# A change to a kernel

A Trainium2 kernel in raw Bass. Each change is traced through the code before it is run; then its result is given, and at the end why.

## The inputs

From the reference program:

~~~python
kernel_name = 'mk_sandwich_d2_jaxref_r4_273b7a'
~~~

The reference program's inputs, by name, type and shape:

~~~text
L0_attn_x: float32 [8, 512, 256]
L0_attn_qkv_w: float32 [256, 768]
L0_attn_qkv_b: float32 [768]
L0_attn_rq_w: float32 [256, 64]
L0_attn_rq_b: float32 [64]
L0_attn_rkv_w: float32 [256, 128]
L0_attn_rkv_b: float32 [128]
L0_attn_rout_w: float32 [64, 256]
L0_attn_rout_b: float32 [256]
L0_attn_out_w: float32 [256, 256]
L0_attn_out_b: float32 [256]
L0_attn_gl_w: float32 [16, 1]
L0_attn_gr_w: float32 [16, 1]
L0_ffn_W1: float32 [1024, 256]
L0_ffn_b1: float32 [1024]
L0_ffn_W2: float32 [256, 1024]
L0_ffn_b2: float32 [256]
L1_attn_W_r: float32 [256, 256]
L1_attn_W_k: float32 [256, 256]
L1_attn_W_v: float32 [256, 256]
L1_attn_W_w: float32 [256, 256]
L1_attn_W_o: float32 [256, 256]
L1_attn_u: float32 [16, 16]
L1_attn_tm_r: float32 [256]
L1_attn_tm_k: float32 [256]
L1_attn_tm_v: float32 [256]
L1_attn_tm_w: float32 [256]
L1_attn_ln_w: float32 [16]
L1_attn_ln_b: float32 [16]
L1_ffn_input_ids: int32 [2, 128]
L1_ffn_gate_w: float32 [16, 256]
L1_ffn_gate_b: float32 [16]
L1_ffn_w13: float32 [16, 256, 256]
L1_ffn_w2: float32 [16, 256, 128]
L1_ffn_w13_s: float32 [256, 256]
L1_ffn_w2_s: float32 [256, 128]
~~~

## The kernel

This version passes the check below. Parts that the changes do not touch are left out, as marked.

~~~python
from contextlib import ExitStack
import concourse.bass as bass
from concourse import mybir
F32 = mybir.dt.float32
F32R = mybir.dt.float32r
BF16 = mybir.dt.bfloat16
ALU = mybir.AluOpType
ACT = mybir.ActivationFunctionType
X = mybir.AxisListType.X
P = 128
B, S, D = 8, 512, 256
NT, NK = S // P, D // P
H, HD = 16, 16
LH, LD, NLAT = 4, 64, 64
CHUNK = S // NLAT
FF = 1024
NF = FF // P
NE, TOPK, INTER = 16, 4, 128
# ... lines 19 to 25 left out
U32 = mybir.dt.uint32
I32 = mybir.dt.int32
ROW = D + 2 * NE
REGION = B * S + P
N_ROWS = NE * REGION
TILES = B * S * TOPK // P + NE
GROUP = 8
Y_RING = 8
LEAD = 4
W13, W2 = NK * 2 * INTER, D
# ... lines 36 to 41 stand in the diff
    x_in=16, var=4, rstd=4, normed=2 * NT, turned=2 * NK, evened=2 * NK, x_free=1, a_final=1, own_a=30,
    pooled=1, q_ps=2, k_ps=2, v_ps=2, rq_ps=1, rkv_ps=1, q_sb=2, k_sb=4, v_sb=2, rq_sb=1, rk_sb=1,
    lat_ps=2, lat_sub=2, lat_exp=2, lat_turned=NT, lat_probs=NT, lat_out=1, lat_normed=1, lat_nt=1, lat_nt_sb=1,
    remote_ps=1, remote=1, remote_gr=1,
    scores=N_LOC, negmax=N_LOC, probs=2 * N_LOC, p_turned=N_LOC, p_sb=N_LOC, o_quad=QUADS, o_kept=QUADS, o_turned=QUADS,
    loc=QUADS, diff=1, gate_z=1, gate_e=1, mixed=1, mixed_t=2, mixed_sb=2, out_ps=1,
    f_lo=1, h_ps=NF, g_hi=NF, g_lo=NF, f_y=NF, fy_sb=2, fy_tok=1,
    r_var=2, r_rstd=2, r_normed=NT, r_turned=NK, r_xt=NK, mix=8, proj=8, v_f=2, v_lo=1, k_f=2, dec=2, decay=1, r_f=2,
    rb=1, bonus_ps=1, bonus=1, v_bc=2 * HD, kv=2 * HD, state=2 * HD, rs=2 * HD, summed=8, o_sb=2, o_tok=1, o_diff=1, o_sq=1,
    o_var=1, o_rstd=1, o_norm=1, o_back=1, o_aff=2, y_in=1, w_ps=1, x_final=1, x_out=16, own_b=3, own_c=6, x_kept=1,
# ... lines 52 to 63 left out
STEPS_ROWS = [name for _ in range(EARLY + 1) for name in ("stat", "norm", "turn", "low_x", "route", "hidden", "place", "down")]
# ... lines 65 to 88 left out
def batches_woven(eng, order, order_end, attention_ffn, rwkv_head, rwkv_tail, expert_rows):
    weave(order, [(STEPS_A, attention_ffn(0))], [])
    with eng.Fori(1, B) as b:
        weave(order, [(STEPS_A, attention_ffn(b))], [(STEPS_HEAD, rwkv_head(b - 1)), (STEPS_TAIL, rwkv_tail(b - 1))])
    weave(order_end, [(STEPS_ROWS, expert_rows())], [(STEPS_HEAD, rwkv_head(B - 1)), (STEPS_TAIL, rwkv_tail(B - 1))])
def program(nc, t, out):
    x3 = nc.dram_tensor("x_after_rwkv", (B, S, D), F32, kind="Internal").ap()
    x_rows = nc.dram_tensor("x_rows", (N_ROWS + P, ROW), F32, kind="Internal").ap()
    y_rows = nc.dram_tensor("y_rows", (B * S * TOPK, D), F32, kind="Internal").ap()
    y_shared = nc.dram_tensor("y_shared", (B, S, D), F32, kind="Internal").ap()
    with ExitStack() as ctx:
        before = ctx.enter_context(nc.sbuf_tensor("before", [P, NE], F32))
# ... lines 101 to 107 left out
        self.eng, self.sem, self.per, self.n, self.base = eng, sem, per, 0, 0
    def start(self, b):
        self.base, self.n = b * self.per, 0
    def link(self, ins, tick=None):
# ... lines 112 to 118 left out
def mid_token_layers(nc, t, x3, x_rows, y_shared, before, rows_out, y_stored, x_stored):
    with ExitStack() as ctx:
        def sb(name, shape, dt=F32):
            return ctx.enter_context(nc.sbuf_tensor(name, shape, dt))
        score_banks = [ctx.enter_context(nc.psum_tensor(f"bank_s{i}", [P, 2, 512], F32)) for i in range(2)]
        bank = [score_banks[i // 2][:, i % 2, :] for i in range(4)] + [ctx.enter_context(nc.psum_tensor(f"bank{i}", [P, 512], F32)) for i in range(4, 8)]
        sem = {n: ctx.enter_context(nc.semaphore(n)) for n in PER if n != "x_out"}
# ... lines 126 to 135 left out
        ident = sb("ident", [P, P])
# ... lines 137 to 247 left out
        def at(b, name, k):
            return b * PER[name] + k
# ... lines 250 to 256 left out
        def _(sp):
# ... lines 258 to 297 left out
            def next_x(b):
                sp.wait_ge(sem["x_free"], at(b, "x_free", 1))
                sp.dma_start(x_new[:], rows(t["x"][bass.ds(b + 1, 1)])).then_inc(sem["x_in"], 16)
            def store(b):
                sp.wait_ge(sem["x_final"], at(b, "x_final", 1))
                sp.dma_start(rows(x3[bass.ds(b, 1)]), x_b[:]).then_inc(x_stored, 16)
# ... lines 304 to 315 left out
            sp.wait_ge(sem["a_final"], B)
# ... lines 317 to 322 left out
            sp.dma_start(e_w_raw[:, 0:W13], t["w13"][NE].rearrange("(k p) n -> p k n", p=P)).then_inc(e_loaded, 16)
            sp.dma_start(e_w_raw[:, W13:], t["w2e"][NE]).then_inc(e_loaded, 16)
            for b in range(EARLY):
                if b + 2 < EARLY:
                    sp.wait_ge(sem["normed"], after("normed", b + 1))
# ... lines 328 to 331 left out
        def _(ve):
# ... lines 333 to 569 left out
            def rwkv_tail(b):
# ... lines 571 to 596 left out
                V.tensor_tensor(r_work[:, 6:8, :], r_work[:, 4:6, :], rf, ALU.mult).then_inc(sem["y_in"], 1)
# ... lines 598 to 606 left out
            def expert_rows():
# ... lines 608 to 617 left out
                for b in range(EARLY):
# ... lines 619 to 628 left out
                    if b >= 2:
                        ve.wait_ge(rows_out[b % 2], 16 * NT * TOPK * (b // 2))
                    for i in range(NT):
                        ins = V.tensor_scalar(e_xr[b % 2][:, i, 0:D], e_x[b % 2][:, i, :], mv[:, 0, i, 0:1], rstd[:, 0, i:i + 1], ALU.subtract, ALU.mult)
                    ins.then_inc(sem["normed"], 1)
                    yield "norm"
                    if b == 0:
                        ve.wait_ge(sem["q_sb"], after("q_sb", 1))
                        V.tensor_tensor(e_w_lo, e_w_raw, e_w_hi.bitcast(F32), ALU.subtract).then_inc(sem["k_sb"], 1)
                    yield "turn"
                    for k in range(NK):
                        ve.wait_ge(sem["evened"], after("evened", NK * b + k + 1))
                        V.tensor_tensor(e_xl[:, k, :], e_xf[:, k, :], e_xh[:, k, :].bitcast(F32), ALU.subtract).then_inc(sem["f_lo"], 1)
# ... lines 642 to 657 left out
                    ve.wait_ge(sem["h_ps"], after("h_ps", 2 * b + 2))
# ... lines 659 to 681 left out
                    V.tensor_tensor(e_hl, e_hf, e_hh.bitcast(F32), ALU.subtract).then_inc(sem["f_y"], 1)
# ... lines 683 to 686 left out
        def _(gp):
            G = nc.gpsimd
            gp.wait_ge(tern_tot, 1)
            G.memset(s_buf[:, :, 0:1], 0.0).then_inc(s_zero, 1)
            gp.wait_ge(const_ready, 1)
            def root(b, side, n):
                v, r = (("var", "rstd"), ("r_var", "r_rstd"))[side]
                gp.wait_ge(sem[v], at(b, v, n))
                G.tensor_tensor(rstd[:, side], vare[:, side], mhalf[:, 0:NT], ALU.pow).then_inc(sem[r], 1)
            def attention_ffn(b):
                for name in STEPS_A:
                    if name == "norm1":
                        root(b, 0, 1)
                    if name == "scores0":
                        gp.wait_ge(sem["remote"], at(b, "remote", 1))
                        G.tensor_tensor(heads(work[:, 10:12, :]), heads(work[:, 6:8, :]), bc(glr[:, 1, :].unsqueeze(1), P, 64, HD), ALU.mult
                                        ).then_inc(sem["remote_gr"], 1)
                    if name == "gate":
                        gp.wait_ge(sem["loc"], at(b, "loc", QUADS))
                        G.tensor_tensor(work[:, 4:6, :], work[:, 0:2, :], work[:, 6:8, :], ALU.subtract).then_inc(sem["diff"], 1)
# ... lines 707 to 713 left out
            def rwkv_head(b):
                rf = r_work[:, 8:10, :]
                for name in STEPS_HEAD:
                    if name == "rnorm":
                        root(b, 1, 1)
                    if name == "scan0":
                        gp.wait_ge(s_zero, 1)
                        gp.wait_ge(sem["r_f"], at(b, "r_f", 2))
                    n = int(name[4:]) if name.startswith("scan") else -1
                    if 0 <= n < N_SCAN:
                        gp.wait_ge(sem["state"], at(b, "state", n + 1))
                        if n >= 8:
                            gp.wait_ge(sem["summed"], at(b, "summed", n // 4 - 1))
                        G.tensor_tensor(p_slot(n), s_buf[:, n % 2, 0:S], rf[:, n // HD, :], ALU.mult).then_inc(sem["rs"], 1)
                    yield name
            def rwkv_tail(b):
                for name in STEPS_TAIL:
                    if name == "o_var":
                        gp.wait_ge(sem["o_var"], at(b, "o_var", 1))
                        G.tensor_tensor(r_small[:, 4, :], r_small[:, 3, :], mhalf[:], ALU.pow).then_inc(sem["o_rstd"], 1)
# ... lines 734 to 736 left out
            def expert_rows():
                gp.wait_ge(sem["a_final"], B)
                G.iota(e_y_row, [[TOPK * P, NT], [0, NE]], base=-1, channel_multiplier=TOPK, allow_small_or_imprecise_dtypes=True)
                G.iota(e_first, [[0, NT], [REGION, NE]], base=1, channel_multiplier=0, allow_small_or_imprecise_dtypes=True).then_inc(e_const, 1)
# ... lines 741 to 744 left out
                for b in range(EARLY + 1):
                    for n, name in enumerate(STEPS_ROWS[:8]):
                        if n == 0 and b < EARLY:
                            gp.wait_ge(sem["var"], after("var", b + 1))
                            G.tensor_tensor(rstd[:, 0], vare[:, 0], mhalf[:, 0:NT], ALU.pow).then_inc(sem["rstd"], 1)
                        if b:
                            if n == 0:
                                gp.wait_ge(sem["loc"], after("loc", 2 * b))
# ... lines 753 to 756 left out
        def _(sc):
            A = nc.scalar.activation
            sc.wait_ge(const_ready, 1)
            def attention_ffn(b):
                yield "norm1"
                for k, src in enumerate((A0, A1)):
                    sc.wait_ge(sem["turned"], at(b, "turned", k + 1))
                    A(xT[:, k, :], src[:], ACT.Copy).then_inc(sem["evened"], 1)
# ... lines 765 to 781 left out
                for half in range(2):
                    for c, src in enumerate((A2, A3)):
                        i = 2 * half + c
                        sc.wait_ge(sem["lat_turned"], at(b, "lat_turned", i + 1))
                        A(work[0:NLAT, 8 + i, :], src[0:NLAT, :], ACT.Copy).then_inc(sem["lat_probs"], 1)
# ... lines 787 to 797 left out
                A(work[0:LD, 5, :], A0[0:LD, :], ACT.Copy).then_inc(sem["lat_nt_sb"], 1)
# ... lines 799 to 802 left out
                for n in range(N_LOC + 2):
                    if n > NT and n % NT == 1:
                        sc.wait_ge(sem["o_quad"], at(b, "o_quad", n // NT))
                        A(o_raw[:], A4[:], ACT.Copy).then_inc(sem["o_kept"], 1)
                        yield f"turn_o{n // NT - 1}"
                    if n < N_LOC:
                        w = 256 if n % NT == 0 else 512
                        sc.wait_ge(sem["p_turned"], at(b, "p_turned", n + 1))
                        A(pt[:, n % 2, :, 0:w], score_banks[n % 2][:, :, 0:w], ACT.Copy).then_inc(sem["p_sb"], 1)
# ... lines 812 to 817 left out
                for k, src in enumerate((A0, A1)):
                    sc.wait_ge(sem["mixed_t"], at(b, "mixed_t", k + 1))
                    A(work[:, 8 + k, :], src[:], ACT.Copy).then_inc(sem["mixed_sb"], 1)
# ... lines 821 to 824 left out
                for k, src in enumerate((A0, A1)):
                    sc.wait_ge(sem["turned"], at(b, "turned", 2 + k + 1))
                    A(hiT[:, k, :], src[:], ACT.Copy).then_inc(sem["evened"], 1)
                yield "turn2"
                for f in range(NF + 2):
                    if f < NF:
                        sc.wait_ge(sem["h_ps"], at(b, "h_ps", f + 1))
# ... lines 832 to 838 left out
                        A(g_hi[:, f % 2, :], work[:, f % 2, :], ACT.Copy).then_inc(sem["g_hi"], 1)
# ... lines 840 to 846 left out
            def rwkv_head(b):
# ... lines 848 to 851 left out
                A(x_b[:], x_tok[:], ACT.Copy).then_inc(sem["x_kept"], 1)
                yield "rnorm"
                for k in range(NK):
                    sc.wait_ge(sem["r_turned"], at(b, "r_turned", k + 1))
                    A(r_xT[:, k, 1:S + 1], RB[k][:], ACT.Copy).then_inc(sem["r_xt"], 1)
# ... lines 857 to 860 left out
                for g in range(2):
                    sc.wait_ge(sem["proj"], at(b, "proj", g + 1))
                    A(v_hi[:, g, :], RB[(2 + g) % 3][:], ACT.Copy)
                    A(vf[:, g, :], RB[(2 + g) % 3][:], ACT.Copy).then_inc(sem["v_f"], 1)
# ... lines 865 to 892 left out
            def expert_rows():
                for b in range(EARLY):
                    yield "stat"
                    if b == 0:
                        sc.wait_ge(e_loaded, 16 * 6)
                        A(e_w_hi, e_w_raw, ACT.Copy).then_inc(sem["q_sb"], 1)
                    yield "norm"
                    for k, src in enumerate((A0, A1)):
                        sc.wait_ge(sem["turned"], after("turned", NK * b + k + 1))
                        A(e_xh[:, k, :], src[:], ACT.Copy)
                        A(e_xf[:, k, :], src[:], ACT.Copy).then_inc(sem["evened"], 1)
# ... lines 904 to 907 left out
                    sc.wait_ge(sem["h_ps"], after("h_ps", 2 * b + 1))
                    A(e_sg, A2[:], ACT.Silu).then_inc(sem["lat_sub"], 1)
                    yield "route"
                    sc.wait_ge(sem["g_lo"], after("g_lo", b + 1))
                    A(e_hh, e_hf, ACT.Copy).then_inc(sem["g_hi"], 1)
# ... lines 913 to 916 left out
                    for j, src in enumerate((A0, A1)):
                        sc.wait_ge(sem["out_ps"], after("out_ps", 2 * b + j + 1))
                        A(e_y[b % 2][:, 2 * j:2 * j + 2, :], src[:].rearrange("p (a d) -> p a d", d=D), ACT.Copy).then_inc(sem["fy_sb"], 1)
# ... lines 920 to 923 left out
        def _(pe):
# ... lines 925 to 951 left out
            def attention_ffn(b):
# ... lines 953 to 1112 left out
                def up(f):
# ... lines 1114 to 1119 left out
                    ins.then_inc(sem["h_ps"], 1)
# ... lines 1121 to 1206 left out
            def rwkv_tail(b):
# ... lines 1208 to 1227 left out
                pe.wait_ge(sem["y_in"], at(b, "y_in", 1))
# ... lines 1229 to 1231 left out
            def expert_rows():
                for b in range(EARLY):
                    yield "stat"
                    yield "norm"
                    pe.wait_ge(sem["normed"], after("normed", b + 1))
# ... lines 1237 to 1252 left out
                    for half, dst in enumerate((A2, A3)):
# ... lines 1254 to 1257 left out
                        ins.then_inc(sem["h_ps"], 1)
# ... lines 1259 to 1284 left out
def expert_layer(nc, t, x3, x_rows, y_rows, y_shared, before, rows_out, y_stored, x_stored, out):
    with ExitStack() as ctx:
        def sb(name, shape, dt=F32):
            return ctx.enter_context(nc.sbuf_tensor(name, shape, dt))
        def semaphores(name, n):
            return [ctx.enter_context(nc.semaphore(f"m_{name}{i}")) for i in range(n)]
        bank = [ctx.enter_context(nc.psum_tensor(f"mbank{i}", [P, 512], F32)) for i in range(8)]
        sem = {n: ctx.enter_context(nc.semaphore("m_" + n)) for n in (*PER2, *PER4)}
        loaded = ctx.enter_context(nc.semaphore("m_loaded"))
        w_loaded = semaphores("w_loaded", W_RING)
        xs_in = semaphores("xs_in", GROUP // 2)
        ys_out = semaphores("ys_out", Y_RING)
# ... lines 1297 to 1304 left out
        ident = sb("m_ident", [P, P])
# ... lines 1306 to 1316 left out
        LATE = B - EARLY
# ... lines 1318 to 1324 left out
        biased = sb("biased", [P, NT, NE + TOPK])
        rest = sb("rest", [P, NT, NE + TOPK])
# ... lines 1327 to 1336 left out
        slot = sb("m_slot", [P, 2, NT, TOPK], U32)
# ... lines 1338 to 1344 left out
        x_all = sb("m_x_all", [P, B, NT, D])
        x_tok = [x_all[:, b] for b in range(EARLY, B)]
        xr = [sb(f"m_xr{i}", [P, NT, ROW]) for i in range(2)]
        xh = sb("m_xh", [P, NK, S], F32R)
        xl = sb("m_xl", [P, NK, S], F32R)
        xf = sb("m_xf", [P, NK, S])
        more = xf[:].rearrange("p k s -> p (k s)")[:, 0:NE * 32].rearrange("p (e n) -> p e n", n=32)
        sg_hf = sb("sg_hf", [P, 2, S])
        sg, hf = sg_hf[:, 0, :], sg_hf[:, 1, :]
# ... lines 1354 to 1365 stand in the diff
                 sg_hf[:].rearrange("p a s -> p (a s)")]
        slots = y_sh[LATE:] + [w.rearrange("p (a d) -> p a d", d=D) for w in whole]
        early_y, n_ahead = slots[:EARLY], len(slots) - 3
        y_sh = early_y + late_y
        y_total = [xs[:, NT * i:NT * i + NT, 0:D] for i in range(2)]
        end_mv = sb("m_end_mv", [P, 2, NT, 2])
# ... lines 1372 to 1377 stand in the diff
            return b * PER2[name] + k
        def bc(ap, *shape):
            return ap.broadcast_to(shape)
        N_LOAD = 6
# ... lines 1382 to 1390 left out
        def _(sp):
            def load_late_x(b):
                if EARLY + b == B - 1:
                    sp.wait_ge(x_stored, 16 * B)
# ... lines 1395 to 1397 left out
            sp.dma_start(ident[:], t["c_ident"]).then_inc(loaded, 16)
# ... lines 1399 to 1407 left out
            def load_weights(n):
                if n >= W_RING:
                    sp.wait_ge(w_split, n - W_RING + 1)
                sp.dma_start(w_raw[:, n % W_RING, 0:W13], t["w13"][EXPERTS[n]].rearrange("(k p) n -> p k n", p=P)).then_inc(w_loaded[n % W_RING], 16)
                sp.dma_start(w_raw[:, n % W_RING, W13:], t["w2e"][EXPERTS[n]]).then_inc(w_loaded[n % W_RING], 16)
            sp.wait_ge(x_stored, 16 * B)
            for par in range(2):
                sp.wait_ge(rows_out[par], 16 * NT * TOPK * len(range(par, EARLY, 2)))
# ... lines 1416 to 1421 left out
            end = table_row(mybir.EngineType.SP, 3, slice(0, NE // 2), N_ROWS - P)
            for e in range(NE // 2):
                sp.dma_start(x_rows[bass.ds(end[e], P)], xs[:, GROUP - 1, :]).then_inc(rows_empty, 16)
            sp.dma_start(x_rows[N_ROWS:N_ROWS + P], xs[:, GROUP - 1, :]).then_inc(rows_empty, 16)
            base = table_row(mybir.EngineType.SP, 1, slice(LEAD, LEAD + GROUP), N_ROWS // P)
            for par in range(2):
                sp.wait_ge(rows_out[par], 16 * NT * TOPK * len(range(par, B, 2)))
            sp.wait_ge(rows_empty, 16 * (NE + 1))
            for u in range(GROUP):
                sp.dma_start(xs[:, u, :], x_rows[bass.ds(base[u] * P, P)]).then_inc(xs_in[u // 2], 16)
            for g in range(1, N_GROUPS):
# ... lines 1433 to 1435 left out
                    sp.wait_ge(w_split, NX)
                if g <= n_ahead:
                    sp.dma_start(y_sh[g - 1], rows(y_shared[g - 1:g])).then_inc(x_in[0], 16)
                base = table_row(mybir.EngineType.SP, 1, slice(g * GROUP + LEAD, g * GROUP + LEAD + GROUP), N_ROWS // P)
# ... lines 1440 to 1448 stand in the diff
            for u in range(Y_RING):
                sp.wait_ge(ys_out[u], 16 * TILES // Y_RING)
            for b in range(2):
                load_y(b)
# ... lines 1453 to 1456 left out
            for b in range(Y4_RING, B):
                sp.wait_ge(sem["y_sum"], b - Y4_RING + 1)
                load_y(b)
            for b in range(B):
                sp.wait_ge(sem["x_final"], b + 1)
                sp.dma_start(rows(out[b:b + 1]), x_all[:, b]).then_inc(sem["x_out"], 16)
            sp.wait_ge(sem["x_out"], B * 16)
        @block.vector
        def _(ve):
# ... lines 1466 to 1479 left out
            V.memset(xs[:, GROUP - 1, 0:D + NE], 0.0)
            V.memset(xs[:, GROUP - 1, D + NE:ROW], 1.0)
# ... lines 1482 to 1486 left out
            own.link(V.tensor_tensor(tri[:], tri[:], ident[:], ALU.subtract))
            V.tensor_scalar(tri[:], tri[:], 0.0, None, ALU.max).then_inc(const_ready, 1)
            def weights_low(n):
                ve.wait_ge(w_hi_made, n + 1)
                c = EXPERTS[n] * WE
                V.tensor_tensor(w_lo[:, c:c + WE], w_raw[:, n % W_RING, :], w_hi[:, c:c + WE].bitcast(F32), ALU.subtract).then_inc(w_split, 1)
            def norm(b):
                ve.wait_ge(sem["rstd"], b + 1)
                if b >= 2:
                    ve.wait_ge(rows_out[(EARLY + b) % 2], 16 * NT * TOPK * ((EARLY + b) // 2))
                for i in range(NT):
                    ins = V.tensor_scalar(xr[b % 2][:, i, 0:D], x_tok[b][:, i, :], mv[:, i, 0:1], rstd[:, i:i + 1], ALU.subtract, ALU.mult)
                ins.then_inc(sem["normed"], 1)
            def x_low(b, k):
                ve.wait_ge(sem["x_f"], at(b, "x_f", k + 1))
                V.tensor_tensor(xl[:, k, :], xf[:, k, :], xh[:, k, :].bitcast(F32), ALU.subtract).then_inc(sem["x_lo"], 1)
# ... lines 1503 to 1521 left out
            def place_rows(b):
# ... lines 1523 to 1525 left out
                own.link(V.tensor_tensor(key[:], bank[7][:, 0:NT * NE].rearrange("p (a e) -> p a e", e=NE), first_row[:], ALU.add))
                own.link(V.tensor_tensor(key[:], key[:], mask[:], ALU.mult))
                V.tensor_tensor(before[:], before[:], batch_sum[:], ALU.add)
                V.tensor_scalar(y_row[:], y_row[:], float(S * TOPK), None, ALU.add)
# ... lines 1530 to 1532 left out
                own.link(V.tensor_scalar(slot[:, b % 2], place[:, :, 0:TOPK], -1.0, None, ALU.add))
                V.memset(said[:, 1:2], 0.0).then_inc(sem["routed"], 1)
            def hidden(b):
                ve.wait_ge(sem["silu"], at(b, "silu", 1))
                ve.wait_ge(sem["gate_up_ps"], at(b, "gate_up_ps", 2))
                V.tensor_tensor(hf, sg, bank[1][:], ALU.mult).then_inc(sem["h_f"], 1)
            def low(b):
                ve.wait_ge(sem["h_hi"], at(b, "h_hi", 1))
                V.tensor_tensor(hl[:], hf, hh[:].bitcast(F32), ALU.subtract).then_inc(sem["h_lo"], 1)
# ... lines 1542 to 1562 left out
            V.scalar_tensor_tensor(table[0:1, 3, 0:NE], bank[7][0:1, 128:128 + NE], -1.0, first_row[0:1, 0, :], ALU.add, ALU.add)
            own.link(V.tensor_tensor(more, bc(bank[7][:, 128:128 + NE].unsqueeze(2), P, NE, 32), steps[:], ALU.is_gt))
            own.link(V.tensor_reduce(tiles[:, 0, :], more, X, ALU.add))
            own.link(V.tensor_tensor_scan(tiles[:, 1, :], tiles[:, 2, :], tiles[:, 0, :], 0.0, ALU.mult, ALU.add))
            for c in range(2):
# ... lines 1568 to 1571 left out
                own.link(V.tensor_tensor(lists[:, c, 3:4], position[:, c:c + 1], lists[:, c, 3:4], ALU.subtract))
                own.link(V.scalar_tensor_tensor(lists[:, c, 1:2], lists[:, c, 0:1], float(REGION // P), lists[:, c, 3:4], ALU.mult, ALU.add))
                V.tensor_scalar(lists[:, c, 1:2], lists[:, c, 1:2], float(N_ROWS // P), None, ALU.min)
                own.link(V.tensor_scalar(lists[:, c, 0:1], lists[:, c, 0:1], float(NE - 1), None, ALU.min))
                own.link(V.tensor_scalar(lists[:, c, 2:3], lists[:, c, 0:1], float(WE), None, ALU.mult))
            V.memset(said[:, 3:4], 0.0).then_inc(const_ready, 1)
            ve.wait_ge(sem["place_ps"], LATE + 2)
# ... lines 1579 to 1621 stand in the diff
                    ve.wait_ge(sem["x_final"], b - 1)
                if b == 0:
                    ve.wait_ge(x_in[0], 16 * (len(range(0, LATE, 2)) + EARLY + n_ahead))
                if b == n_ahead:
                    ve.wait_ge(x_in[1], 16 * (len(range(1, LATE, 2)) + EARLY - n_ahead))
                for h in range(2):
                    ins = V.tensor_tensor(y_total[b % 2][:, 2 * h:2 * h + 2, :], bank[2 * (b % 4) + h][:].rearrange("p (a d) -> p a d", d=D), y_sh[b][:, 2 * h:2 * h + 2, :], ALU.add)
                ins.then_inc(sem["y_odd"], 1)
# ... lines 1630 to 1643 left out
            for b in range(B + 1):
# ... lines 1645 to 1648 left out
                if b < B:
                    end_sum(b)
            end_add(B - 1)
        @block.gpsimd
        def _(gp):
            G = nc.gpsimd
            gp.wait_ge(loaded, 16 * N_LOAD)
            G.iota(position[:], [[P, 2]], base=0, channel_multiplier=1, allow_small_or_imprecise_dtypes=True)
            G.iota(y_row[:], [[TOPK * P, NT], [0, NE]], base=EARLY * S * TOPK - 1, channel_multiplier=TOPK, allow_small_or_imprecise_dtypes=True)
            G.iota(first_row[:], [[0, NT], [REGION, NE]], base=1, channel_multiplier=0, allow_small_or_imprecise_dtypes=True)
            G.iota(steps[:], [[0, NE], [P, 32]], base=0, channel_multiplier=0, allow_small_or_imprecise_dtypes=True).then_inc(const_ready, 1)
            def root(n):
                gp.wait_ge(sem["var"], n + 1)
                G.tensor_tensor(rstd[:], vare[:], mhalf[:], ALU.pow).then_inc(sem["rstd"], 1)
            def rows_to_experts(b):
                gp.wait_ge(sem["routed"], at(b, "routed", 2))
                for i in range(NT):
                    for k in range(TOPK):
                        G.indirect_dma_start(x_rows, bass.IndirectOffsetOnAxis(slot[:, b % 2, i, k:k + 1], 0), xr[b % 2][:, i, :], None
                                             ).then_inc(rows_out[(EARLY + b) % 2], 16)
            root(0)
            for b in range(LATE):
# ... lines 1671 to 1682 stand in the diff
            for b in range(B):
                end_root(b)
        @block.scalar
        def _(sc):
            A = nc.scalar.activation
            def weights_high(n):
                sc.wait_ge(w_loaded[n % W_RING], 32 * (n // W_RING + 1))
                c = EXPERTS[n] * WE
                A(w_hi[:, c:c + WE], w_raw[:, n % W_RING, :], ACT.Copy).then_inc(w_hi_made, 1)
            def x_parts(b, k):
                sc.wait_ge(sem["turned"], at(b, "turned", k + 1))
                A(xh[:, k, :], bank[5 + k][:], ACT.Copy)
                A(xf[:, k, :], bank[5 + k][:], ACT.Copy).then_inc(sem["x_f"], 1)
            def route_exp(b):
                sc.wait_ge(sem["route_ps"], at(b, "route_ps", 1))
                A(re_[:], bank[4][:, 0:NT * NE], ACT.Exp, scale=-1.0).then_inc(sem["route_e"], 1)
            def silu(b):
                sc.wait_ge(sem["gate_up_ps"], at(b, "gate_up_ps", 1))
                A(sg, bank[0][:], ACT.Silu).then_inc(sem["silu"], 1)
            def high(b):
                sc.wait_ge(sem["h_f"], at(b, "h_f", 1))
                A(hh[:], hf, ACT.Copy).then_inc(sem["h_hi"], 1)
            def y_keep(b):
                for j in range(2):
                    sc.wait_ge(sem["y_ps"], at(b, "y_ps", j + 1))
                    A(y_sh[EARLY + b][:, 2 * j:2 * j + 2, :].rearrange("p a d -> p (a d)"), bank[2 + j][:], ACT.Copy).then_inc(sem["y_kept"], 1)
# ... lines 1709 to 1716 left out
            for b in range(LATE):
                silu(b)
# ... lines 1719 to 1725 left out
                y_keep(b)
                if b + 1 < LATE:
                    route_exp(b + 1)
            sc.wait_ge(list_ready, 1)
# ... lines 1730 to 1763 stand in the diff
                    ins = A(y_total[b % 2][:, i, :], y_total[b % 2][:, i, :], ACT.Identity, bias=end_mean[:, b % 2, i:i + 1], scale=end_rstd[:, b % 2, i:i + 1])
                ins.then_inc(sem["y_normed"], 1)
        @block.tensor
        def _(pe):
            T = nc.tensor
            def turn_x(b, k):
                pe.wait_ge(sem["normed"], at(b, "normed", 1))
                for i in range(NT):
                    ins = T.transpose(bank[5 + k][:, i * P:(i + 1) * P], xr[b % 2][:, i, k * P:(k + 1) * P], ident[:])
                ins.then_inc(sem["turned"], 1)
            def route(b):
                pe.wait_ge(sem["x_f"], at(b, "x_f", NK))
                for i in range(NT):
                    for k in range(NK):
                        ins = T.matmul(bank[4][:, i * NE:(i + 1) * NE], xf[:, k, i * P:(i + 1) * P], gate_w[:, k, :],
                                       start=k == 0, stop=k == NK - 1)
                ins.then_inc(sem["route_ps"], 1)
            def count_rows(b):
                pe.wait_ge(sem["routed"], at(b, "routed", 1))
                o = bank[7]
# ... lines 1784 to 1788 left out
            def product(o, w_cols, m_hi, m_lo, first, last):
                c = EXPERTS[0] * WE + w_cols
                terms = ((w_hi, m_hi), (w_hi, m_lo), (w_lo, m_hi))
                for n, (w, m) in enumerate(terms):
                    ins = T.matmul(o, w[:, c:c + P], m, start=first and n == 0, stop=last and n == 2)
                return ins
            def gate_up(b):
                pe.wait_ge(sem["x_lo"], at(b, "x_lo", NK))
                for half in range(2):
                    for k in range(NK):
                        ins = product(bank[half][:], k * 2 * INTER + half * INTER, xh[:, k, :], xl[:, k, :], k == 0, k == NK - 1)
                    ins.then_inc(sem["gate_up_ps"], 1)
            def down(b):
                pe.wait_ge(sem["h_lo"], at(b, "h_lo", 1))
                if b:
                    pe.wait_ge(sem["y_kept"], at(b, "y_kept", 0))
                c = EXPERTS[0] * WE + W13
                for i in range(NT):
                    o = bank[2 + i // 2][:, (i % 2) * D:(i % 2) * D + D]
                    terms = ((hh, w_hi), (hl, w_hi), (hh, w_lo))
                    for n, (h, w) in enumerate(terms):
                        ins = T.matmul(o, h[:, i * P:(i + 1) * P], w[:, c:c + W2], start=n == 0, stop=n == 2)
                    if i % 2:
                        ins.then_inc(sem["y_ps"], 1)
# ... lines 1813 to 1826 left out
            pe.wait_ge(const_ready, 3)
            T.matmul(bank[7][:, 128:128 + NE], ones[:], before[:], start=True, stop=True).then_inc(sem["place_ps"], 1)
            pe.wait_ge(const_ready, 4)
            for a in range(3):
# ... lines 1831 to 1890 stand in the diff
                        ins = T.matmul(o[h][:], ident[:], y4[b % Y4_RING][:, 2 * h:2 * h + 2, k, :], start=k == 0, stop=k == TOPK - 1)
                ins.then_inc(sem["y_sum"], 1)
def constants():
    import numpy as np
# ... lines 1895 to 1966 left out
~~~

## The check

Each version is built for the chip and then run in the instruction-level simulator with its race detector on. The run must end, and the outputs must be finite and agree with the reference within bounds. A version can fail by a data race, a semaphore race, a deadlock, NaN or inf, wrong values, a read of memory that it has not written, or a refusal by the build. The simulator fills memory that was never written with NaN and refuses most reads of bytes that still belong to an earlier tile.

## Change 1, to the kernel above

~~~diff
--- before.py
+++ after.py
@@ -36,6 +36,11 @@
 WE = W13 + W2
 EARLY = 6
 W_RING = 4
+X_AHEAD = 3
+H_BEHIND = 2
+Y_BEHIND = 4
+SLOTS = 4
+Y_BY_ACT = (0, 2)
 Y4_RING = 6
 N_GROUPS = TILES // GROUP
 PER = dict(
@@ -1354,12 +1359,12 @@
         hh, hl = sb("hh", [P, S], F32R), sb("hl", [P, S], F32R)
         xs = sb("m_xs", [P, GROUP, ROW])
         s_xh, s_xl = (x[:].rearrange("p k (a c) -> p (k a) c", c=D) for x in (xh, xl))
-        s_g, s_h, s_hh, s_hl = (h[:, 0:2 * P].rearrange("p (a c) -> p a c", c=P) for h in (sg, hf, hh, hl))
+        s_g, s_h, s_hh, s_hl = (h[:, 0:SLOTS * P].rearrange("p (a c) -> p a c", c=P) for h in (sg, hf, hh, hl))
         ys = w_in_ys[:, 0:Y_RING * D].rearrange("p (a d) -> p a d", d=D)
-        y_idx = sb("m_y_idx", [P, Y_RING], U32)
+        y_idx = sb("m_y_idx", [P, 2 * Y_RING], U32)
         n_y4 = NT * TOPK * D
         y4 = [w[:].bitcast(F32)[:, i * n_y4:(i + 1) * n_y4].rearrange("p (i k d) -> p i k d", i=NT, k=TOPK) for i in range(Y4_RING // 2) for w in (w_lo, w_hi)]
-        y_in = [(sem_, n + 16) for sem_, n in [(xs_in[u], 32 * N_GROUPS + 32 * (u == 0)) for u in range(GROUP // 2)]
+        y_in = [(sem_, n + 16) for sem_, n in [(xs_in[u], 32 * N_GROUPS) for u in range(GROUP // 2)]
                 + [(w_loaded[u], 32 * len(range(u, NX, W_RING))) for u in range(W_RING)]]
         late_y = y_sh[:LATE]
         whole = [xf[:].rearrange("p k s -> p (k s)"), w_in_ys[:, Y_RING * D:], w_in_ys[:, 0:n_y4 // TOPK], w_in_ys[:, n_y4 // TOPK:2 * n_y4 // TOPK],
@@ -1372,6 +1377,16 @@
         end_vare = sb("m_end_vare", [P, 2, NT])
         end_rstd = sb("m_end_rstd", [P, 2, NT])
         end_mean = sb("m_end_mean", [P, 2, NT])
+        x_ps = [bank[i % 2][:, i // 2 * D:i // 2 * D + D] for i in range(SLOTS)]
+        gu_ps = [bank[2 + i % 2][:, i // 2 * 2 * INTER:(i // 2 + 1) * 2 * INTER] for i in range(SLOTS)]
+        h_ps = [bank[4 + i % 2][:, i // 2 * P:i // 2 * P + P] for i in range(SLOTS)]
+        y_ps = [bank[6 + i % 2][:, i // 2 * D:i // 2 * D + D] for i in range(SLOTS)]
+        def by_act(s):
+            return s % SLOTS in Y_BY_ACT
+        def evicted(s):
+            n = sum(by_act(i) == by_act(s) for i in range(s + 1))
+            return (sem["y_kept"], at(LATE, "y_kept", 0) + n) if by_act(s) else (sem["y_odd"], n)
+        n_odd = sum(not by_act(i) for i in range(TILES))
         def weights_of(b):
             return range(1 + b * NE // LATE, 1 + (b + 1) * NE // LATE)
         def at(b, name, k):
@@ -1440,9 +1455,6 @@
                 for u in range(GROUP):
                     sp.wait_ge(sem["h_f"], at(LATE, "h_f", 0) + g * GROUP + u - GROUP + 1)
                     sp.dma_start(xs[:, u, :], x_rows[bass.ds(base[u] * P, P)]).then_inc(xs_in[u // 2], 16)
-            for u in range(2):
-                sp.wait_ge(sem["h_f"], at(LATE, "h_f", 0) + TILES - GROUP + u + 1)
-                sp.dma_start(xs[:, u, :], x_rows[N_ROWS:N_ROWS + P]).then_inc(xs_in[u // 2], 16)
             def load_y(b):
                 sp.dma_start(y4[b % Y4_RING].rearrange("p i k d -> p i (k d)"),
                              y_rows[b * S * TOPK:(b + 1) * S * TOPK].rearrange("(i p k) d -> p i (k d)", p=P, k=TOPK)).then_inc(y_in[b][0], 16)
@@ -1579,43 +1591,47 @@
             for a in range(3):
                 ins = V.tensor_copy(table[0:1, a, LEAD:LEAD + TILES], bank[5 + a][0:1, 0:TILES])
             ins.then_inc(list_ready, 1)
-            def weighted(s, g, u, e):
+            def weighted(s, u, e):
                 ve.wait_ge(sem["silu"], at(LATE, "silu", 0) + s + 1)
-                y = u % Y_RING
-                if u >= Y_RING or not (isinstance(g, int) and g == 0):
-                    ve.wait_ge(ys_out[y], g * (16 * GROUP // Y_RING) + u // Y_RING * 16)
+                y = s % (2 * Y_RING)
                 V.tensor_copy(y_idx[:, y:y + 1], xs[:, u, bass.ds(e + (D + NE), 1)].bitcast(U32))
-                V.scalar_tensor_tensor(s_h[:, u % 2, :], s_g[:, u % 2, :], xs[:, u, bass.ds(e + D, 1)], bank[2 + u % 2][:, INTER:2 * INTER], ALU.mult, ALU.mult
+                V.scalar_tensor_tensor(s_h[:, s % SLOTS, :], s_g[:, s % SLOTS, :], xs[:, u, bass.ds(e + D, 1)], gu_ps[s % SLOTS][:, INTER:2 * INTER], ALU.mult, ALU.mult
                                        ).then_inc(sem["h_f"], 1)
-            def low_h(s, u):
+            def low_h(s):
                 ve.wait_ge(sem["h_hi"], at(LATE, "h_hi", 0) + s + 1)
-                V.tensor_tensor(s_hl[:, u % 2, :], bank[4 + u % 2][:, 0:P], s_hh[:, u % 2, :].bitcast(F32), ALU.subtract).then_inc(sem["h_lo"], 1)
-            def low_x(s, u):
+                V.tensor_tensor(s_hl[:, s % SLOTS, :], h_ps[s % SLOTS], s_hh[:, s % SLOTS, :].bitcast(F32), ALU.subtract).then_inc(sem["h_lo"], 1)
+            def low_x(s):
                 ve.wait_ge(sem["x_f"], at(LATE, "x_f", 0) + s + 1)
-                V.tensor_tensor(s_xl[:, u % 4, :], bank[u % 2][:, 0:D], s_xh[:, u % 4, :].bitcast(F32), ALU.subtract).then_inc(sem["x_lo"], 1)
-            def y_odd(s, u):
+                V.tensor_tensor(s_xl[:, s % SLOTS, :], x_ps[s % SLOTS], s_xh[:, s % SLOTS, :].bitcast(F32), ALU.subtract).then_inc(sem["x_lo"], 1)
+            def y_odd(s):
                 ve.wait_ge(sem["y_ps"], at(LATE, "y_ps", 0) + s + 1)
-                V.tensor_copy(ys[:, u % Y_RING, :], bank[6 + u % 2][:, 0:D]).then_inc(sem["y_odd"], 1)
+                if s >= Y_RING:
+                    ve.wait_ge(ys_out[s % Y_RING], s // Y_RING * 16)
+                V.tensor_copy(ys[:, s % Y_RING, :], y_ps[s % SLOTS]).then_inc(sem["y_odd"], 1)
             def experts(cols):
                 return table_row(mybir.EngineType.DVE, 0, cols, NE - 1)
-            def group(g, first, e):
+            def group(g, e):
                 for u in range(GROUP):
                     s = g * GROUP + u
-                    weighted(s, g, u, e[u])
-                    if u or not first:
-                        low_h(s - 1, (u - 1) % GROUP)
-                    low_x(s + 2, (u + 2) % GROUP)
-                    if u % 2 and (u > 1 or not first):
-                        y_odd(s - 2, (u - 2) % GROUP)
+                    weighted(s, u, e[u])
+                    if s >= H_BEHIND:
+                        low_h(s - H_BEHIND)
+                    if s + X_AHEAD < TILES:
+                        low_x(s + X_AHEAD)
+                    if s >= Y_BEHIND and not by_act(s - Y_BEHIND):
+                        y_odd(s - Y_BEHIND)
             ve.wait_ge(list_ready, 1)
             e = experts(slice(LEAD, LEAD + GROUP))
-            low_x(0, 0)
-            low_x(1, 1)
-            group(0, True, e)
+            for s in range(X_AHEAD):
+                low_x(s)
+            group(0, e)
             for g in range(1, N_GROUPS):
-                group(g, False, experts(slice(g * GROUP + LEAD, g * GROUP + LEAD + GROUP)))
-            low_h(TILES - 1, GROUP - 1)
-            y_odd(TILES - 1, GROUP - 1)
+                group(g, experts(slice(g * GROUP + LEAD, g * GROUP + LEAD + GROUP)))
+            for s in range(TILES - H_BEHIND, TILES):
+                low_h(s)
+            for s in range(TILES - Y_BEHIND, TILES):
+                if not by_act(s):
+                    y_odd(s)
             def end_sum(b):
                 ve.wait_ge(sem["y_sum"], b + 1)
                 if b >= 2:
@@ -1671,12 +1687,13 @@
                 if b + 1 < LATE:
                     root(b + 1)
                 rows_to_experts(b)
-            def rows_to_tokens(s, g, u):
-                gp.wait_ge(sem[("y_kept", "y_odd")[u % 2]], (0 if u % 2 else at(LATE, "y_kept", 0)) + g * (GROUP // 2) + u // 2 + 1)
-                G.indirect_dma_start(y_rows, bass.IndirectOffsetOnAxis(y_idx[:, u % Y_RING:u % Y_RING + 1], 0), ys[:, u % Y_RING, :], None,
-                                     bounds_check=B * S * TOPK - 1, oob_is_err=False).then_inc(ys_out[u % Y_RING], 16)
+            def rows_to_tokens(s):
+                gp.wait_ge(*evicted(s))
+                y = s % (2 * Y_RING)
+                G.indirect_dma_start(y_rows, bass.IndirectOffsetOnAxis(y_idx[:, y:y + 1], 0), ys[:, s % Y_RING, :], None,
+                                     bounds_check=B * S * TOPK - 1, oob_is_err=False).then_inc(ys_out[s % Y_RING], 16)
             for s in range(TILES):
-                rows_to_tokens(s, s // GROUP, s % GROUP)
+                rows_to_tokens(s)
             def end_root(b):
                 gp.wait_ge(sem["var"], LATE + b + 1)
                 G.tensor_tensor(end_rstd[:, b % 2], end_vare[:, b % 2], mhalf[:], ALU.pow).then_inc(sem["rstd"], 1)
@@ -1730,34 +1747,35 @@
             end = table_row(mybir.EngineType.Activation, 3, slice(NE // 2, NE), N_ROWS - P)
             for e in range(NE // 2):
                 sc.dma_start(x_rows[bass.ds(end[e], P)], xs[:, GROUP - 1, :]).then_inc(rows_empty, 16)
-            def silu_s(s, u):
+            def silu_s(s):
                 sc.wait_ge(sem["gate_up_ps"], at(LATE, "gate_up_ps", 0) + s + 1)
-                A(s_g[:, u % 2, :], bank[2 + u % 2][:, 0:INTER], ACT.Silu).then_inc(sem["silu"], 1)
-            def high_h(s, u):
+                A(s_g[:, s % SLOTS, :], gu_ps[s % SLOTS][:, 0:INTER], ACT.Silu).then_inc(sem["silu"], 1)
+            def high_h(s):
                 sc.wait_ge(sem["normed"], at(LATE, "normed", 0) + s + 1)
-                A(s_hh[:, u % 2, :], bank[4 + u % 2][:, 0:P], ACT.Copy).then_inc(sem["h_hi"], 1)
-            def high_x(s, u):
+                A(s_hh[:, s % SLOTS, :], h_ps[s % SLOTS], ACT.Copy).then_inc(sem["h_hi"], 1)
+            def high_x(s):
                 sc.wait_ge(sem["turned"], at(LATE, "turned", 0) + s + 1)
-                A(s_xh[:, u % 4, :], bank[u % 2][:, 0:D], ACT.Copy).then_inc(sem["x_f"], 1)
-            def y_even(s, u):
+                A(s_xh[:, s % SLOTS, :], x_ps[s % SLOTS], ACT.Copy).then_inc(sem["x_f"], 1)
+            def y_even(s):
                 sc.wait_ge(sem["y_ps"], at(LATE, "y_ps", 0) + s + 1)
-                A(ys[:, u % Y_RING, :], bank[6 + u % 2][:, 0:D], ACT.Copy).then_inc(sem["y_kept"], 1)
-            def group(g, first):
-                for u in range(GROUP):
-                    s = g * GROUP + u
-                    silu_s(s, u)
-                    if u or not first:
-                        high_h(s - 1, (u - 1) % GROUP)
-                    high_x(s + 2, (u + 2) % GROUP)
-                    if u % 2 == 0 and (u > 1 or not first):
-                        y_even(s - 2, (u - 2) % GROUP)
-            high_x(0, 0)
-            high_x(1, 1)
-            group(0, True)
-            for g in range(1, N_GROUPS):
-                group(g, False)
-            high_h(TILES - 1, GROUP - 1)
-            y_even(TILES - 2, GROUP - 2)
+                if s >= Y_RING:
+                    sc.wait_ge(ys_out[s % Y_RING], s // Y_RING * 16)
+                A(ys[:, s % Y_RING, :], y_ps[s % SLOTS], ACT.Copy).then_inc(sem["y_kept"], 1)
+            for s in range(X_AHEAD):
+                high_x(s)
+            for s in range(TILES):
+                silu_s(s)
+                if s >= H_BEHIND:
+                    high_h(s - H_BEHIND)
+                if s + X_AHEAD < TILES:
+                    high_x(s + X_AHEAD)
+                if s >= Y_BEHIND and by_act(s - Y_BEHIND):
+                    y_even(s - Y_BEHIND)
+            for s in range(TILES - H_BEHIND, TILES):
+                high_h(s)
+            for s in range(TILES - Y_BEHIND, TILES):
+                if by_act(s):
+                    y_even(s)
             for b in range(B):
                 sc.wait_ge(sem["y_mean"], b + 1)
                 for i in range(NT):
@@ -1831,60 +1849,63 @@
                 for c, n in enumerate((P, TILES - P)):
                     ins = T.matmul(bank[5 + a][0:1, c * P:c * P + n], lists[:, c, a:a + 1], ident[:, 0:n], start=True, stop=True)
             ins.then_inc(sem["place_ps"], 1)
-            def turn_s(s, g, u):
-                pe.wait_ge(xs_in[u // 2], g * 32 + 32)
+            def turn_s(s):
+                u = s % GROUP
+                pe.wait_ge(xs_in[u // 2], s // GROUP * 32 + 32)
                 for k in range(NK):
-                    ins = T.transpose(bank[u % 2][:, k * P:(k + 1) * P], xs[:, u, k * P:(k + 1) * P], ident[:])
+                    ins = T.transpose(x_ps[s % SLOTS][:, k * P:(k + 1) * P], xs[:, u, k * P:(k + 1) * P], ident[:])
                 ins.then_inc(sem["turned"], 1)
-            def gate_up_s(s, u, c):
+            def gate_up_s(s, c):
                 pe.wait_ge(sem["x_lo"], at(LATE, "x_lo", 0) + s + 1)
                 n = 0
                 for k in range(NK):
                     terms = ((s_xh, w_hi), (s_xh, w_lo), (s_xl, w_hi))
                     for x, w in terms:
-                        ins = T.matmul(bank[2 + u % 2][:, 0:2 * INTER], x[:, u % 4, k * P:(k + 1) * P], w[:, bass.ds(c + k * 2 * INTER, 2 * INTER)],
+                        ins = T.matmul(gu_ps[s % SLOTS], x[:, s % SLOTS, k * P:(k + 1) * P], w[:, bass.ds(c + k * 2 * INTER, 2 * INTER)],
                                        start=n == 0, stop=n == 5)
                         n += 1
                 ins.then_inc(sem["gate_up_ps"], 1)
-            def turn_h(s, u):
+            def turn_h(s):
                 pe.wait_ge(sem["h_f"], at(LATE, "h_f", 0) + s + 1)
-                T.transpose(bank[4 + u % 2][:, 0:P], s_h[:, u % 2, :], ident[:]).then_inc(sem["normed"], 1)
-            def down_s(s, g, u, c, reused):
+                T.transpose(h_ps[s % SLOTS], s_h[:, s % SLOTS, :], ident[:]).then_inc(sem["normed"], 1)
+            def down_s(s, c):
                 pe.wait_ge(sem["h_lo"], at(LATE, "h_lo", 0) + s + 1)
-                if reused:
-                    pe.wait_ge(sem[("y_kept", "y_odd")[u % 2]], (0 if u % 2 else at(LATE, "y_kept", 0)) + g * (GROUP // 2) + u // 2)
+                if s >= SLOTS:
+                    pe.wait_ge(*evicted(s - SLOTS))
                 terms = ((s_hh, w_hi), (s_hh, w_lo), (s_hl, w_hi))
                 for n, (h, w) in enumerate(terms):
-                    ins = T.matmul(bank[6 + u % 2][:, 0:D], h[:, u % 2, :], w[:, bass.ds(c + W13, W2)], start=n == 0, stop=n == 2)
+                    ins = T.matmul(y_ps[s % SLOTS], h[:, s % SLOTS, :], w[:, bass.ds(c + W13, W2)], start=n == 0, stop=n == 2)
                 ins.then_inc(sem["y_ps"], 1)
             def columns(cols):
                 return table_row(mybir.EngineType.PE, 2, cols, (NE - 1) * WE)
-            def group(g, first, c):
+            def group(g, c):
                 for u in range(GROUP):
                     s = g * GROUP + u
-                    gate_up_s(s, u, c[u + LEAD])
-                    if u or not first:
-                        turn_h(s - 1, (u - 1) % GROUP)
-                    turn_s(s + 2, g + (u + 2) // GROUP, (u + 2) % GROUP)
-                    if u > 1 or not first:
-                        down_s(s - 2, g - (u < 2), (u - 2) % GROUP, c[u + LEAD - 2], not first or u > 3)
+                    gate_up_s(s, c[u + LEAD])
+                    if s >= H_BEHIND:
+                        turn_h(s - H_BEHIND)
+                    if s + X_AHEAD < TILES:
+                        turn_s(s + X_AHEAD)
+                    if s >= Y_BEHIND:
+                        down_s(s - Y_BEHIND, c[u + LEAD - Y_BEHIND])
             pe.wait_ge(w_split, NX)
             pe.wait_ge(list_ready, 1)
             pe.wait_ge(sem["y_kept"], at(LATE, "y_kept", 0))
             c = columns(slice(0, GROUP + LEAD))
-            turn_s(0, 0, 0)
-            turn_s(1, 0, 1)
-            group(0, True, c)
+            for s in range(X_AHEAD):
+                turn_s(s)
+            group(0, c)
             for g in range(1, N_GROUPS):
-                group(g, False, columns(slice(g * GROUP, g * GROUP + GROUP + LEAD)))
+                group(g, columns(slice(g * GROUP, g * GROUP + GROUP + LEAD)))
             c = columns(slice(TILES, TILES + LEAD))
-            turn_h(TILES - 1, GROUP - 1)
-            for u in range(2):
-                down_s(TILES - 2 + u, N_GROUPS - 1, GROUP - 2 + u, c[u + LEAD - 2], True)
+            for s in range(TILES - H_BEHIND, TILES):
+                turn_h(s)
+            for s in range(TILES - Y_BEHIND, TILES):
+                down_s(s, c[s - TILES + LEAD])
             for b in range(B):
                 pe.wait_ge(y_in[b][0], y_in[b][1])
                 if b >= 4:
-                    pe.wait_ge(sem["y_odd"], TILES // 2 + b - 3)
+                    pe.wait_ge(sem["y_odd"], n_odd + b - 3)
                 o = bank[2 * (b % 4):2 * (b % 4) + 2]
                 for h in range(2):
                     for k in range(TOPK):
~~~

### Trace

1. Hunks in order.
- Constants: X_AHEAD=3, H_BEHIND=2, Y_BEHIND=4, SLOTS=4, Y_BY_ACT=(0,2).
- `s_g, s_h, s_hh, s_hl` grow to 4 slots of 128 columns; `y_idx` goes from 8 to 16 columns; the `y_in` threshold for xs_in[0] loses 32.
- New `x_ps`, `gu_ps`, `h_ps`, `y_ps`: 4 slots over 2 banks each (0/1, 2/3, 4/5, 6/7). New `by_act`, `evicted`, `n_odd`.
- SP: the two dummy tile loads are removed.
- DVE: `weighted` loses its ys_out wait, `y_odd` gains one, and the order and distances change.
- Pool: `rows_to_tokens` uses `evicted(s)` and s % 16.
- ACT: same slots, with a ys_out wait in `y_even`.
- PE: same slots, new distances, column index c[u+LEAD-4], and a new tail.

2. Sizes. TILES = 16384/128+16 = 144 and N_GROUPS = 18. SLOTS*P = 512 = S, so `h[:, 0:SLOTS*P]` fits sg, hf, hh and hl exactly. s_xh has (k a) = 4 slots of 256. x_ps slot 3 is bank1[256:512], and the gu and y slots are likewise 256 fp32 wide; h_ps slots are 0:128 and 128:256. Each output stays inside one 2 KiB bank. `y_idx` adds 32 bytes per partition.

3. Dummy loads and xs_in. Does any wait still need the removed increments? The last turn is turn_s(143), guarded by `if s + X_AHEAD < TILES`; its wait is 17*32+32 = 576 on xs_in[3], reached by 18 groups of 32. y_in[0] is 576+16, matching the removal of the two extra loads. For an even tile, turn_s(s) needs the load of s+1, which waits for weighted(s-7). PE reaches turn_s(s) in trip s-3, after gate_up(s-7). No cycle.

4. Evicted counts. by_act holds for even s. evicted(0) = (y_kept, base+1), evicted(1) = (y_odd, 1), evicted(143) = (y_odd, 72). down_s(4) waits for evicted(0) and down_s(143) for evicted(139) = (y_odd, 70). n_odd = 72, equal to the old TILES//2. All counts agree.

5. Column indices. c = columns(g*8 .. g*8+12), so c[j] belongs to tile g*8+j-4. gate_up_s uses c[u+4], tile s; down_s(s-4) uses c[u], tile s-4. In the tail c starts at table column 144, tile 140, and c[s-144+4] gives c[0] for 140 and c[3] for 143. Correct.

6. Is anything waited for in a circle? In trip s, PE gate_up(s) needs low_x(s) from DVE trip s-3; turn_h(s-2) needs weighted(s-2); down_s(s-4) needs low_h(s-4) from DVE trip s-2. DVE weighted(s) needs silu(s), which needs gate_up(s). low_h(s-2) needs high_h(s-2), then turn_h(s-2). low_x(s+3) needs turn_s(s+3). y_odd(s-4) needs down_s(s-4). At the start, three turns meet three high_x and three low_x; at the end, high_h and low_h for 142 and 143 precede y 140..143. Each dependency points backward or to an earlier step of the same trip. No deadlock.

7. SBUF slot reuse at s=8.
- s_g: silu(8) overwrites tile 4; gate_up(8) waited for low_x(8), issued after weighted(5), so weighted(4) is finished.
- s_h: weighted(8) follows gate_up(8), after turn_h(4) from PE trip 6.
- s_xh: high_x(8) follows turn_s(8) in PE trip 5, after gate_up(4).
- s_hh and s_hl: turn_h(8) is in PE trip 10, after down_s(4) in trip 8.

These close. The newly used upper columns of hf and hh at the first trips had late-layer readers; PE waits `sem["y_kept"], at(LATE, "y_kept", 0)` first, downstream of all of them.

8. ys and y_idx. Does the lost ys_out wait expose y_idx? weighted(20) writes column 4, last used by scatter 4. y_even(12) waited for ys_out[4] >= 16, the landing of scatter 4, in ACT trip 16; silu(20) comes later on ACT and weighted(20) waits for it. For odd tile 21, y_odd(13) on DVE in trip 17 waited for scatter 5. The 16-column ring is covered. ys itself is guarded by the moved wait. Each ys_out threshold is met only by earlier scatters of that slot, since scatter s follows eviction s. The last `sp.wait_ge(ys_out[u], 16 * TILES // Y_RING)` is 288 = 18*16. Closed.

9. PSUM bytes. gate_up(8) overwrites gu slot 0 of tile 4, whose reader is finished (step 7). turn_s(8) overwrites x slot 0 of tile 4; gate_up(4) and (5) waited for low_x. turn_h(8) overwrites tile 4 in h_ps; down_s(5) in PE trip 9 waited for low_h(5). y_ps waits for evicted(s-4). No byte is overwritten while still needed. Groups on PE are issued whole, so a start in one half never interrupts an open accumulation in the other; the Trainium skill's PSUM page says the clearing touches bits, not data.

10. PSUM banks. Each pair of slots now shares one bank: gu_ps[0] and gu_ps[2] are both bank 2. Is PE's write of gate_up(8) into gu_ps[0] ordered against readers of gu_ps[2], tile 6? gate_up(8) waits x_lo for low_x(8), which DVE issues in trip 5: `weighted(s...)`, low_h(3), low_x(8). That proves weighted(5), not weighted(6). silu(6) waits only for gate_up(6). The first PE wait that implies weighted(6) is turn_h(6), placed after gate_up_s(8) in trip 8. So PE may write bank2[0:256] while ACT reads bank2[256:384] or DVE reads bank2[384:512]. In the old order low_x(8) followed weighted(6), so the same bank was free.

11. The same question elsewhere. turn_s(5) writes bank1[0:256] in PE trip 2, after gate_up(2), which proves low_x(2) only; high_x(3) and low_x(3) read x_ps[3] = bank1[256:512], and nothing orders them with turn_s(5). down_s(6) writes bank6[256:512] after evicted(2), while y_even(4) reads bank6[0:256] unordered. turn_h(s) proves low_h(s-3) only, so bank 4 or 5 may be read by low_h(s-2). All four pairs lose bank separation, on all 128 partitions.

12. Do disjoint columns excuse this? The Trainium skill's PSUM page says they do not: two different engines in one bank and quadrant at once raise PSUM_COLLISION even at disjoint columns, and raw code must guard by bank. The check counts a PSUM bank conflict as a race. Whether its detector works by bank or by bytes is not shown by any printed line; by bytes, step 9 finds nothing.

13. Weighing. Counts, indices, SBUF rings, the y_idx ring and progress all close. The one fault is the unordered sharing of a PSUM bank between PE writes and ACT/DVE reads, possible from the first trips and repeated over most of the 144 tiles; turn_s(2) into bank 0 beside high_x(0) and low_x(0) is the earliest. A bank conflict is the forecast, with doubt only about how fine the detector is.

Verdict before the run: it fails with a data race (chance of passing: 42 in 100).

### Result

The version failed with a data race.

~~~text
PsumBankConflict: PSUM bank conflict (core 0): PE WRITE(mbank0) and the earlier Activation READ(mbank0) both use PSUM bank 0, partitions 0-31, and nothing orders them: the earlier instruction is Activation instruction #1227 and engine PE is only synchronized with Activation instructions through #1218.
Prior Instruction I-11763 : ACT Activation wait:S[m_turned]>=5 out=[dt.float32r@m_xh_set:[[1024, 128], [1, 256]]] in=[dt.float32@mbank0_set:[[512, 128], [1, 256]], 0, 1, 0] func=ActivationFunctionType.Copy  update:S[m_x_f]++1
Current Instruction I-13029 :  PE Matmult wait:S[m_xs_in1]>=32 out=[dt.float32@mbank0_set+256:[[512, 128], [1, 128]]] in=[dt.float32@m_ident_set:[[128, 128], [1, 128]], dt.float32@m_xs_set+576:[[2304, 128], [1, 128]]] start_tensor_calc=True stop_tensor_calc=True is_transpose=True tile_size=(128, 128) tile_position=(0, 0) 
~~~

## Trying a fix

Step 13 names this pair, extending steps 10 and 11. Activation #1227 (m_turned>=5) is high_x(0) reading mbank0; PE I-13029 is turn_s(2) writing mbank0+256. Each PE write needs the last reader of tile s-2, its bank partner, finished, at all four stages.

~~~diff
--- before.py
+++ after.py
@@ -1853,4 +1853,6 @@
                 u = s % GROUP
                 pe.wait_ge(xs_in[u // 2], s // GROUP * 32 + 32)
+                if s >= 2:
+                    pe.wait_ge(sem["x_lo"], at(LATE, "x_lo", 0) + s - 1)
                 for k in range(NK):
                     ins = T.transpose(x_ps[s % SLOTS][:, k * P:(k + 1) * P], xs[:, u, k * P:(k + 1) * P], ident[:])
@@ -1858,4 +1860,6 @@
             def gate_up_s(s, c):
                 pe.wait_ge(sem["x_lo"], at(LATE, "x_lo", 0) + s + 1)
+                if s >= 2:
+                    pe.wait_ge(sem["h_f"], at(LATE, "h_f", 0) + s - 1)
                 n = 0
                 for k in range(NK):
@@ -1868,9 +1872,11 @@
             def turn_h(s):
                 pe.wait_ge(sem["h_f"], at(LATE, "h_f", 0) + s + 1)
+                if s >= 2:
+                    pe.wait_ge(sem["h_lo"], at(LATE, "h_lo", 0) + s - 1)
                 T.transpose(h_ps[s % SLOTS], s_h[:, s % SLOTS, :], ident[:]).then_inc(sem["normed"], 1)
             def down_s(s, c):
                 pe.wait_ge(sem["h_lo"], at(LATE, "h_lo", 0) + s + 1)
-                if s >= SLOTS:
-                    pe.wait_ge(*evicted(s - SLOTS))
+                if s >= 2:
+                    pe.wait_ge(*evicted(s - 2))
                 terms = ((s_hh, w_hi), (s_hh, w_lo), (s_hl, w_hi))
                 for n, (h, w) in enumerate(terms):
~~~

Each added wait proves the last read of tile s-2, and through it the ACT read before it, so PE, ACT and DVE take turns on every bank. The awaited DVE or ACT steps sit two trips before the waiting PE step, in the prologue, or, for the tail's waits, ahead of their own step for tile s, so progress holds, the prologue and tail included. Counts are s-1 for tile s-2, and evicted(s-2) keeps the parity. A fault hidden behind the first conflict, in a ring or at a phase edge, remains the main doubt. Chance of passing: 88 in 100.

The patched version passed the check.

The pass confirms that the four waits on tile s-2 order the shared banks and leave no deadlock; the patched version was not run on a chip. The patch cures the fault. It gives up the four-deep PSUM reuse: each stage now waits at distance two, `evicted(s - 2)` in place of `evicted(s - SLOTS)`, while `X_AHEAD`, `H_BEHIND`, `Y_BEHIND` and the SBUF slots stay. The four waits, three added and one changed, were tested only together, so none is proven alone. For `y_ps` the sentence on an ACT read before the last read does not apply: each tile has one reader, ACT for even tiles in bank 6 and DVE for odd tiles in bank 7, and `evicted(s - 2)` proves that reader finished.

## Why change 1 failed

The deciding rule comes from the message and the Trainium skill's PSUM page: two engines on one bank and quadrant need ordering, even at disjoint columns. Before the change, `turn_s(2, ...)` came after `gate_up_s(0, ...)`, whose `x_lo` wait implied `low_x(0)` and therefore `high_x(0)`. The new prologue, `for s in range(X_AHEAD)`, issues `turn_s(2)` before any `gate_up_s`, so PE has not yet waited for either read.

A chip is at risk too (not run). If the accesses overlap, the page gives `PSUM_COLLISION`, status 1004, and mostly wrong data for the reader.

The trace in hindsight. Steps 10 and 12 decide the case and hold: the mechanism, and the bank rule at disjoint columns. Step 13 names the pair that the message reports, but its "one fault" is too narrow. ACT and DVE reads of one bank were unordered as well: `high_x(2)` waits for `turn_s(2)`, which did not wait for `low_x(0)`, and both read bank 0. The page counts two such reads as a collision; no message shows one. The wait added to `turn_s` orders this pair too. Recounted: `evicted(139)` is 70, the last `turn_s` wait on `xs_in[3]` is 576, and `gate_up(8)` proves only `weighted(5)`. The result settles the doubt in step 12: between two engines in PSUM, the detector orders by bank and partitions, not by bytes. The conflicts on the `gu_ps`, `h_ps` and `y_ps` banks in steps 10 and 11 follow from the code, but no message shows them. The patched version adds a wait on tile s-2 for each of them as well as for `x_ps`.

To carry over. When more PSUM slots are packed into the same banks and producers run further ahead, check each PE write against the ACT and DVE accesses to every slot in that bank, and the ACT and DVE accesses against each other, the prologue included, not only those to the same columns.
